# A change to a kernel

A Trainium2 kernel in raw Bass. Each change is traced through the code before it is run; then its result is given, and at the end why.

## The inputs

From the reference program:

~~~python
kernel_name = 'mk_flamingo_gated_d4_seqx_r4_1551c4'
~~~

The reference program's inputs, by name, type and shape:

~~~text
x: float32 [2, 1024, 256]
ctx_1024: float32 [2, 77, 256]
mask_BxS2_bf1: bool [2, 77]
g_xattn: float32 [4]
g_ffn: float32 [4]
L0_xattn_fm_w: float32 [16, 16]
L0_xattn_fm_b: float32 [16]
L0_xattn_fc_w: float32 [256, 512]
L0_xattn_fc_b: float32 [256]
L0_ffn_wg_red: float32 [16, 256]
L0_ffn_wg: float32 [8, 16]
L0_ffn_w1: float32 [8, 256, 1024]
L0_ffn_b1: float32 [8, 1024]
L0_ffn_w2: float32 [8, 1024, 256]
L0_ffn_b2: float32 [8, 256]
L1_xattn_W_lin: float32 [512, 256]
L1_xattn_b_lin: float32 [256]
L1_xattn_W_gate: float32 [512, 256]
L1_xattn_b_gate: float32 [256]
L1_ffn_gate_w: float32 [8, 256]
L1_ffn_w_gate: float32 [8, 256, 352]
L1_ffn_w_up: float32 [8, 256, 352]
L1_ffn_w_down: float32 [8, 352, 256]
L1_ffn_sw_gate: float32 [256, 352]
L1_ffn_sw_up: float32 [256, 352]
L1_ffn_sw_down: float32 [352, 256]
L1_ffn_shared_gate_w: float32 [1, 256]
L2_xattn_WQ: float32 [16, 256, 64]
L2_xattn_WK: float32 [16, 256, 64]
L2_xattn_WV: float32 [16, 256, 64]
L2_xattn_WO: float32 [1024, 256]
L2_ffn_w1: float32 [1024, 256]
L2_ffn_conv_w: float32 [1024, 1, 3]
L2_ffn_conv_b: float32 [1024]
L2_ffn_w2: float32 [256, 1024]
L3_xattn_g_x: float32 [256]
L3_xattn_b_x: float32 [256]
L3_xattn_g_l: float32 [256]
L3_xattn_b_l: float32 [256]
L3_xattn_Wq: float32 [256, 1024]
L3_xattn_Wkv: float32 [256, 2048]
L3_xattn_Wout: float32 [1024, 256]
L3_xattn_g_o: float32 [256]
L3_xattn_b_o: float32 [256]
L3_ffn_cn_w1: float32 [256, 256]
L3_ffn_cn_b1: float32 [256]
L3_ffn_cn_w2: float32 [256, 128]
L3_ffn_cn_b2: float32 [128]
L3_ffn_cn_w3: float32 [128, 64]
L3_ffn_cn_b3: float32 [64]
L3_ffn_cn_w4: float32 [64, 1]
L3_ffn_cn_b4: float32 [1]
L3_ffn_gc_w1: float32 [256, 128]
L3_ffn_gc_b1: float32 [128]
L3_ffn_gc_w2: float32 [128, 64]
L3_ffn_gc_b2: float32 [64]
L3_ffn_gc_w3: float32 [64, 1]
L3_ffn_gc_b3: float32 [1]
L3_ffn_adaptive_range: float32 [1]
~~~

## The kernel

This version passes the check below. Parts that the changes do not touch are left out, as marked.

~~~python
from contextlib import ExitStack
import numpy as np
import concourse.bass as bass
from concourse import mybir
F32 = mybir.dt.float32
BF16 = mybir.dt.bfloat16
U8 = mybir.dt.uint8
U32 = mybir.dt.uint32
ALU = mybir.AluOpType
ACT = mybir.ActivationFunctionType
AX = mybir.AxisListType
P = 128
B, S, D = 2, 1024, 256
T = B * S
# ... lines 15 to 20 stand in the diff
NG = 4
GC = HC // NG
# ... lines 23 to 28 left out
TS = 128
SUB = TS // P
SLOTS = {1: (T - E0) // TS + E0, 3: (2 * T - E1) // TS + E1}
NSL = max(SLOTS.values()) + 1
# ... lines 33 to 38 left out
MAGIC = float(3 * 2 ** 22)
NEG = -1.0e30
EPS_LN = 1e-5
ALL_STAGES = (0, 1, 2, 3, 4, 5, 6, 7)
def build(nc, A, out, stages=ALL_STAGES):
    ctx = ExitStack()
    with ctx:
        def sb(name, shape, dt=F32):
            return ctx.enter_context(nc.sbuf_tensor(name, shape, dt))
# ... lines 48 to 54 stand in the diff
        ident = sb("ident", [P, P])
        identb = sb("identb", [P, P], BF16)
        ones = sb("ones", [P, P])
        gates = sb("gates", [P, 8])
        tg = sb("tg", [P, 8])
        sgn = sb("sgn", [P, 4])
        lnst = sb("lnst", [P, NT, 6])
        lnmv = sb("lnmv", [P, NT, 2])
        lnve = sb("lnve", [P, NT])
        lnsd = sb("lnsd", [P, NT])
        lnrs = sb("lnrs", [P, NT])
        WE = sb("w_even", [P, 9216])
# ... lines 67 to 73 stand in the diff
        def cut(region, at, *shape, rows=P, dt=F32):
            n = int(np.prod(shape))
            words = n if dt == F32 else n // 2
            v = region[0:rows, at:at + words]
            if dt != F32:
                v = v.bitcast(dt)
            if len(shape) == 2:
                v = v.rearrange("p (a b) -> p a b", a=shape[0])
            if len(shape) == 3:
                v = v.rearrange("p (a b c) -> p a b c", a=shape[0], b=shape[1])
            return v
# ... lines 85 to 91 left out
        s0_qf = cut(AR, 0, NG, T)
# ... lines 93 to 97 left out
        s4_wo = cut(WE, 6144, 8, D)
        s4_caus = cut(WE, 8192, GC)
# ... lines 100 to 107 stand in the diff
        s1_bt = [cut(AR, 7168 + 8 * i, HID0 // P) for i in range(3)]
        s1_wgr = cut(AR, 8256, KD, 16)
        s1_xrt = cut(AR, 8288, T, rows=16)
# ... lines 111 to 116 left out
        s1_rwt = cut(AR, 10652, T, rows=E0)
        RT = 12704
        rt = [cut(AR, RT + 144 * i, NT, 9) for i in range(8)]
# ... lines 120 to 126 stand in the diff
        up_tri = cut(AR, RP, P)
        selc = cut(AR, RP + 128, NT, 8)
        rk = cut(AR, RP + 256, NT, 8)
        sc_ab = [cut(AR, RP + 384 + 128 * i, NT, 8) for i in range(2)]
        ex8 = [cut(AR, RP + 640 + 8 * i, 8) for i in range(6)]
        pos_f = cut(AR, RP + 688, 2, NT)
        pos_i = cut(AR, RP + 720, 2, NT).bitcast(U32)
        tmp8 = cut(AR, RP + 752, NT, 8)
        es_m = cut(AR, RP + 880, NSL, 8)
# ... lines 136 to 141 stand in the diff
        s2_t = cut(AR, 0, B, S, rows=C)
        s2_a = cut(AR, 2048, B, S, rows=C)
        s2_sq = cut(AR, 4096, S, rows=C)
        s2_wct = cut(AR, 5120, KD, T)
# ... lines 146 to 151 left out
        s3_w = [(cut(r, at, KD, 2 * I1), cut(r, at + 1408, 3, D)) for r, at in ((WO, 0), (WO, 2176), (WO, 4352), (otf, 0))]
# ... lines 153 to 160 left out
        s5_qt = cut(AR, 0, KD, T, dt=BF16)
        s5_srow = cut(AR, 2048, T)
        s5_y = cut(AR, 4096, HID2 // P, S)
        s5_q2f = [cut(WO, 6144 + HID2 * i, HID2) for i in range(2)]
# ... lines 165 to 171 stand in the diff
        s5_cw = cut(small, 256, HID2 // P, 4)
        s5_n = cut(small, 288, 16)
# ... lines 174 to 192 left out
        s6_ot = [cut(xnf, S * c, S) for c in range(4)] + [OT[:, c, :] for c in range(4)]
        s6_gb = cut(small, 400, 4, KD)
# ... lines 195 to 200 left out
        s6_both = bass.AP(tensor=at2.tensor, offset=at2.offset, ap=[at2.ap[0], [512 - C, 2], [1, C]])
# ... lines 202 to 212 left out
        s7_h1 = cut(AR, 0, KD, T)
        s7_h2 = cut(AR, 4096, T)
        s7_h3 = cut(AR, 6144, T, rows=64)
        s7_c = cut(AR, 8192, T)
# ... lines 217 to 219 left out
        s7_gh2 = cut(small, 524, B)
# ... lines 221 to 228 stand in the diff
        memset_done = sem("memset_done")
        dve_chain = sem("dve_chain")
        act_chain = sem("act_chain")
        wa_in = {s: sem(f"wa{s}_in") for s in (1, 3)}
        w_in = [sem(f"w{s}_in") for s in range(8)]
        ln_var, ln_std, ln_xn = sem("ln_var"), sem("ln_std"), sem("ln_xn")
# ... lines 235 to 238 left out
        we_in = {(s, i): sem(f"we{s}_{i}_in") for s, i in ((3, 1),)}
# ... lines 240 to 264 left out
        n7_mm, n7_act, n7_dve = sem("n7_mm"), sem("n7_act"), sem("n7_dve")
# ... lines 266 to 284 stand in the diff
            eng.wait_ge(stage_end, 4 * ends[s])
        ln_no = {}
# ... lines 287 to 298 stand in the diff
            n += 0 if s == 5 else 1
        at_no = {s: i for i, s in enumerate(x for x in stages if x in (0, 4))}
        gt_no = {s: i for i, s in enumerate(x for x in stages if x in (1, 3))}
# ... lines 302 to 316 left out
        def _(sp):
            def ld(dst, src, s):
                sp.dma_start(dst, src).then_inc(s, 16)
            for b in range(4):
                ld(X[:, 4 * b:4 * b + 4, :], A["x"].rearrange("(t p) d -> p t d", p=P)[:, 4 * b:4 * b + 4, :], const_in)
            ld(ident[:, :], A["c_ident"], const_in)
            ld(ones[:, :], A["c_ones"], const_in)
# ... lines 324 to 327 left out
            def before(s):
                i = stages.index(s)
                if i >= 2:
                    sp.wait_ge(stage_end, 4 * (i - 1))
            def now(s):
                i = stages.index(s)
                if i >= 1:
                    sp.wait_ge(stage_end, 4 * i)
            def vo_trip(s):
# ... lines 337 to 339 left out
                for u in range(4):
                    b, half = u // 2, u % 2
                    sp.wait_ge(vo_sb, B * H * a + 8 * (u + 1))
                    sp.dma_start(vo_dram[a, b, 8 * half:8 * half + 8].rearrange("h c d -> c h d"),
                                 vt[:, u % 2]).then_inc(vo_out[u], 16)
                for u in range(4):
                    sp.wait_ge(vo_out[u], 16 * (a + 1))
                for b in range(B):
                    flat = vo_dram[a, b].rearrange("h c d -> (h c) d")
                    sp.dma_start(VO[:, b, 0:NF - 1], flat[0:(NF - 1) * P].rearrange("(f p) d -> p f d", p=P)).then_inc(vo_in, 16)
                    sp.dma_start(VO[0:FL, b, NF - 1], flat[(NF - 1) * P:HC]).then_inc(vo_in, 16)
            def expert_tiles(st):
                top = 1 if st == 1 else 2
# ... lines 353 to 359 stand in the diff
                for i in range(SLOTS[st]):
                    q = i % nb
                    if i >= nb:
                        rows(i - nb + 3)
                        up = "mu_act" if st == 1 else "mu_mm"
                        sp.wait_ge(per[up, st], base[up, st] + n_up * (i - nb + 1))
                    elif st == 3 and i == nb - 1:
                        sp.wait_ge(dn_mm, dn_base[3] + NT)
                    e = sp.value_load(es_i[0:1, i:i + 1], min_val=0, max_val=7)
                    w1, w2 = per["w1_in", st, q], per["w2_in", st, q]
                    if st == 1:
                        ld(s1_w[q][0], A["s1_w1"][bass.ds(e, 1)].rearrange("e (k p) h -> (e p) k h", p=P), w1)
                        ld(s1_bt[q], A["s1_b1"][bass.ds(e, 1)].rearrange("e p m -> (e p) m"), w1)
                    else:
                        ld(s3_w[q][0], A["s3_wgu"][bass.ds(e, 1)].rearrange("e (k p) h -> (e p) k h", p=P), w1)
                    if i >= nb:
                        sp.wait_ge(per["md_mm", st], base["md_mm", st] + SUB * (i - nb + 1))
                    if st == 1:
                        ld(s1_w[q][1], A["s1_w2"][bass.ds(e, 1)].rearrange("e (m p) d -> (e p) m d", p=P), w2)
                    else:
# ... lines 380 to 392 stand in the diff
                    ld(s0_bd, A["s0_bd"].rearrange("u p m -> p u m"), w_in[0])
# ... lines 394 to 398 left out
                elif s == 1:
# ... lines 400 to 404 left out
                    ld(up_tri, A["c_tri"], wa_in[1])
                    ld(es_n[:, 0:24], A["c_n"], wa_in[1])
                    expert_tiles(1)
# ... lines 408 to 413 stand in the diff
                    ld(s3_w[3][1][0:96, 2], A["s3_wd"][E1, 256:I1], we_in[3, 1])
# ... lines 415 to 417 left out
                    ld(up_tri, A["c_tri"], wa_in[3])
                    ld(es_n[:, 0:24], A["c_n"], wa_in[3])
                    expert_tiles(3)
                elif s == 4:
                    ld(s4_wk, A["s4_wk"].rearrange("(k p) n -> p k n", p=P), w_in[4])
                    ld(s4_wv, A["s4_wv"].rearrange("(k p) n -> p k n", p=P), w_in[4])
# ... lines 424 to 429 stand in the diff
                    ld(s5_w2, A["s5_w2t"].rearrange("(m p) d -> p m d", p=P), w_in[5])
                    ld(s5_cw, A["s5_cw"], w_in[5])
                elif s == 6:
                    ld(s6_gb, A["s6_gb"], w_in[6])
# ... lines 434 to 439 left out
                elif s == 7:
                    for dst, src in ((s7_w1, A["s7_w1"].rearrange("(k p) n -> p k n", p=P)),
# ... lines 442 to 445 left out
                        ld(dst, src, w_in[7])
            sp.wait_ge(stage_end, 4 * len(stages))
            for b in range(4):
                sp.dma_start(out.rearrange("(t p) d -> p t d", p=P)[:, 4 * b:4 * b + 4, :], X[:, 4 * b:4 * b + 4, :]).then_inc(out_done, 16)
            sp.wait_ge(out_done, 64)
        @block.tensor
        def _(pe):
            def mm(o, lhsT, rhs, start=True, stop=True, **kw):
                return pe.matmul(o, lhsT, rhs, start=start, stop=stop, **kw)
            def layer_norm(n, tr):
                for g in range(4):
                    pe.wait_ge(ln_xn, NT * xn_no[n] + 4 * g + 4)
                    for k in range(KD):
                        for j in range(4):
                            last = pe.transpose(PS[:, 2 * g + k, j * P:(j + 1) * P], XN[:, 4 * g + j, k * P:(k + 1) * P], ident[:, :])
                        last.then_inc(ln_tr, 1)
                pe.wait_ge(ln_fa, 4 * (tr + 1))
                pe.wait_ge(ln_fv, 4 * (tr + 1))
# ... lines 464 to 526 left out
            def stage4():
# ... lines 528 to 539 left out
                for u in range(B * H):
# ... lines 541 to 544 left out
                    mm(PS[:, u % 4, 0:B * C], s4_wqt[r:r + 64, h // 2, kc * P:(kc + 1) * P], s4_kt[r:r + 64, h // 2]).then_inc(prep_mm, 1)
# ... lines 546 to 549 left out
                    mm(PS[0:C, 4 + u % 4, 0:D], s4_vt[r:r + 64, h // 2, b * C:(b + 1) * C], s4_wo[r:r + 64, h // 2]).then_inc(vo_mm, 1)
# ... lines 551 to 561 left out
            def places(st):
                pe.wait_ge(per["ps_sel", st], base["ps_sel", st] + 1)
                sel = selc.rearrange("p t e -> p (t e)")
                mm(PS[:, 4, 0:P], up_tri, sel)
                mm(PS[:, 4, P:2 * P], ones[:, :], sel).then_inc(per["ps_mm", st], 1)
            def expert_tiles(st):
                n_up = HID0 // P if st == 1 else 3
                wts = s1_w if st == 1 else s3_w
                def turn(i):
                    pe.wait_ge(per["xs_in", st, i % 2], base["xs_in", st, i % 2] + 16 * (i // 2 + 1))
                    if i >= 1:
                        pe.wait_ge(per["tx_sb", st], base["tx_sb", st] + i)
# ... lines 574 to 577 left out
                    last.then_inc(per["tx_mm", st], 1)
                turn(0)
                for i in range(SLOTS[st] + 1):
                    if i < SLOTS[st]:
                        q, w = i % 2, i % WBUF[st]
                        pe.wait_ge(per["w1_in", st, w], (32 if st == 1 else 16) * (i // WBUF[st] + 1))
                        pe.wait_ge(per["tx_sb", st], base["tx_sb", st] + i + 1)
                        for m in range(n_up):
                            u = n_up * i + m
                            if u >= 4:
                                pe.wait_ge(per["mu_act" if st == 1 else "mu_sb", st], base["mu_act" if st == 1 else "mu_sb", st] + u - 3)
                            if st == 1:
                                for k in range(KD):
                                    last = mm(PS[:, u % 4, 0:TS], wts[w][0][:, k, m * P:(m + 1) * P], mx_t[st][q][:, k], start=(k == 0), stop=(k == 1))
                            else:
                                rows = I1C[m]
                                for half in range(2):
                                    for k in range(KD):
                                        c0 = half * I1 + m * P
                                        last = mm(PS[0:rows, u % 4, half * TS:(half + 1) * TS], wts[w][0][:, k, c0:c0 + rows], mx_t[st][q][:, k],
                                                  start=(k == 0), stop=(k == 1))
                            last.then_inc(per["mu_mm", st], 1)
                        if i + 1 < SLOTS[st]:
                            turn(i + 1)
                    if i >= 1:
                        q, w = (i - 1) % 2, (i - 1) % WBUF[st]
                        pe.wait_ge(per["w2_in", st, w], (16 if st == 1 else 32) * ((i - 1) // WBUF[st] + 1))
                        pe.wait_ge(per["mu_act" if st == 1 else "mu_sb", st], base["mu_act" if st == 1 else "mu_sb", st] + n_up * i)
                        for j in range(SUB):
                            n = SUB * (i - 1) + j
                            if n >= 2:
                                pe.wait_ge(per["md_sb", st], base["md_sb", st] + n - 1)
# ... lines 610 to 612 left out
                                last = mm(PS[:, 4 + n % 2, 0:D], h[0:rows, m, j * P:(j + 1) * P], wts[w][1][0:rows, m], start=(m == 0), stop=(m == n_up - 1))
                            last.then_inc(per["md_mm", st], 1)
# ... lines 615 to 620 stand in the diff
                    last.then_inc(gt_mm, 1)
                pe.wait_ge(gv_sb, 1)
# ... lines 623 to 633 left out
                pe.wait_ge(per["pos_sb", 1], 1)
# ... lines 635 to 642 left out
            def stage3():
                layer_norm(ln_no[3], tr_no[3])
# ... lines 645 to 652 left out
                pe.wait_ge(per["pos_sb", 3], base["pos_sb", 3] + 1)
# ... lines 654 to 682 left out
            def stage2():
# ... lines 684 to 703 left out
                for t in range(NT):
# ... lines 705 to 707 left out
                    for k in range(4):
                        src = XNT if k < 2 else s2_wct
                        last = mm(PS[:, 6 + t % 2, :], src[:, k % 2, t * P:(t + 1) * P], s2_w[:, k], start=(k == 0), stop=(k == 3))
                    last.then_inc(x2_mm, 1)
            def stage5():
                pe.wait_ge(q5_n, 1)
                mm(PS[:, 0, 0:2], ones[:, :], s5_n[:, 0:2]).then_inc(q5_s, 1)
                for t in range(NT):
# ... lines 716 to 721 left out
                    mm(PS[:, 4 + t // 4, (t % 4) * P:(t % 4 + 1) * P], ones[:, :], s5_dg[t % 2]).then_inc(q5_tr, 1)
# ... lines 723 to 725 left out
                for b in range(B):
# ... lines 727 to 741 left out
                    for i in range(10):
# ... lines 743 to 758 left out
                        if i >= 2:
# ... lines 760 to 763 left out
                            for m in range(8):
# ... lines 765 to 771 stand in the diff
                        last = pe.transpose(PS[:, k, b * C:(b + 1) * C], s6_cn[:, b, k * P:(k + 1) * P], ident[0:C, 0:C])
# ... lines 773 to 816 left out
                def p_turn(u, i):
                    pe.wait_ge(a6_p, 2 * u + (1 if i < 2 else 2))
                    bank = bank_free((i, u))
                    src = s6_p[u % 2][i // 2]
# ... lines 821 to 889 left out
            def stage7():
# ... lines 891 to 902 left out
                for cyc in range(3):
                    base = 20 * cyc
                    for i in range(20):
# ... lines 906 to 914 left out
                        elif i < 12:
                            tb = i - 8
                            pe.wait_ge(n7_act, base + 2 * tb + 2)
                            for k in range(KD):
                                last = mm(o, s7_w2[:, k], s7_h1[:, k, tb * 512:(tb + 1) * 512], start=(k == 0), stop=(k == 1))
                        elif i < 16:
                            tb = i - 12
                            pe.wait_ge(n7_act, base + 8 + tb + 1)
                            last = mm(o[0:64], s7_w3, s7_h2[:, tb * 512:(tb + 1) * 512])
                        else:
                            tb = i - 16
                            pe.wait_ge(n7_act, base + 12 + tb + 1)
# ... lines 927 to 943 left out
        def _(act):
            chain = [0]
            def link(ins):
                chain[0] += 1
                ins.then_inc(act_chain, 1)
                act.wait_ge(act_chain, chain[0])
            def layer_norm(n, tr=None, gb=None):
                act.wait_ge(ln_var, n + 1)
                act.activation(lnsd[:, :], lnve[:, :], ACT.Sqrt).then_inc(ln_std, 1)
                if tr is None:
                    return
                for g in range(4):
                    act.wait_ge(ln_tr, 8 * tr + 2 * g + 1)
                    dst = XNT[:, 0, g * 512:(g + 1) * 512]
                    if gb is None:
                        act.activation(dst, PS[:, 2 * g, :], ACT.Copy).then_inc(ln_fa, 1)
                    else:
                        act.activation(dst, PS[:, 2 * g, :], ACT.Identity, bias=gb[:, 3, 0:1], scale=gb[:, 2, 0:1]).then_inc(ln_fa, 1)
# ... lines 962 to 991 left out
            def stage4():
                layer_norm(ln_no[4], tr_no[4])
                pb = 20 if 0 in stages else 0
                for n in range(16):
                    act.wait_ge(prep_mm, pb + n + 1)
                    act.activation((s4_kt, s4_vt)[n % 2][:, n // 2], PS[:, n % 8, 0:B * C], ACT.Copy).then_inc(prep_sb, 1)
# ... lines 998 to 1002 left out
            def stage1():
# ... lines 1004 to 1013 left out
                for i in range(SLOTS[1]):
# ... lines 1015 to 1017 left out
                    if i >= 2:
                        act.wait_ge(per["md_mm", 1], base["md_mm", 1] + SUB * (i - 1))
                    for m in range(M):
                        act.wait_ge(per["mu_mm", 1], base["mu_mm", 1] + M * i + m + 1)
                        act.activation(s1_h[q][:, m], PS[:, (M * i + m) % 4, 0:TS], ACT.Gelu, bias=s1_bt[w][:, m:m + 1]).then_inc(per["mu_act", 1], 1)
            def stage3():
# ... lines 1024 to 1035 left out
                for u in range(3 * SLOTS[3]):
                    rows = I1C[u % 3]
                    act.wait_ge(per["mu_mm", 3], base["mu_mm", 3] + u + 1)
                    if u >= 2:
                        act.wait_ge(per["mu_sb", 3], base["mu_sb", 3] + u - 1)
                    act.activation(s3_s[0:rows, u % 2, 0:TS], PS[0:rows, u % 4, 0:TS], ACT.Silu).then_inc(per["mu_act", 3], 1)
# ... lines 1042 to 1058 left out
            def stage5():
                layer_norm(ln_no[5])
# ... lines 1061 to 1088 left out
                                act.wait_ge(t5_o, u - 1)
                            act.activation(s5_q2t[:, u % 2], PS[:, u % 2, :].bitcast(BF16), ACT.Copy).then_inc(t5_q2t, 1)
# ... lines 1091 to 1099 stand in the diff
                    last = act.activation(s6_cnt[:, k], PS[:, k, 0:B * C], ACT.Identity, bias=s6_gb[:, 1, k:k + 1], scale=s6_gb[:, 0, k:k + 1])
                last.then_inc(cn6_f, 1)
# ... lines 1102 to 1122 left out
                for u in range(NU + 5):
# ... lines 1124 to 1146 left out
                    if even:
# ... lines 1148 to 1153 left out
                        if u >= 4 and (u // 2 - 2) % 32 >= 28:
# ... lines 1155 to 1157 left out
                            act.activation(lnsd[:, t:t + 2], lnve[:, t:t + 2], ACT.Sqrt).then_inc(o6_sd, 1)
# ... lines 1159 to 1195 left out
        def _(pool):
            if 0 in stages:
                pool.memset(s0_kfb, 0.0).then_inc(memset_done, 1)
            pool.memset(zero[:, :], 0.0).then_inc(memset_done, 1)
            pool.wait_ge(memset_done, 2 if 0 in stages else 1)
# ... lines 1201 to 1225 stand in the diff
                if s == 6:
                    pool.memset(WE[:, 8704:9012], 0.0).then_inc(z6_in, 1)
                    pool.memset(s6_mkb, 0.0).then_inc(z6_in, 1)
                    pool.wait_ge(g6_sb, 1)
                    pool.wait_ge(ln_xn, NT * (xn_no[ln_no[6]] + 1))
                    pool.tensor_tensor(X[:, :, :], X[:, :, :], s6_gob[:, 1].unsqueeze(1).broadcast_to([P, NT, D]), ALU.add).then_inc(x6_b, 1)
                meet(pool, s)
        @block.vector
        def _(dve):
            chain = [0]
            def link(ins):
# ... lines 1237 to 1250 stand in the diff
                    dve.tensor_scalar(XN[:, t, :], src[:, t, :], lnmv[:, t, 0:1], lnrs[:, t:t + 1], ALU.subtract, ALU.mult).then_inc(ln_xn, 1)
                if tr is None:
                    dve.wait_ge(ln_xn, NT * (xn_no[n] + 1))
                    return
                for g in range(4):
                    dve.wait_ge(ln_tr, 8 * tr + 2 * g + 2)
                    dst = XNT[:, 1, g * 512:(g + 1) * 512]
                    if gb is None:
                        dve.tensor_copy(dst, PS[:, 2 * g + 1, :]).then_inc(ln_fv, 1)
                    else:
                        dve.tensor_scalar(dst, PS[:, 2 * g + 1, :], gb[:, 2, 1:2], gb[:, 3, 1:2], ALU.mult, ALU.add).then_inc(ln_fv, 1)
# ... lines 1262 to 1271 left out
            def attention(s, gate):
# ... lines 1273 to 1279 left out
                for t in range(NT + 4):
# ... lines 1281 to 1302 left out
                    if 1 <= t <= NT:
# ... lines 1304 to 1307 left out
                        link(dve.tensor_reduce(at_sum[:, q], hc, AX.X, ALU.add))
                        link(dve.reciprocal(at_rec[:, q], at_sum[:, q]))
                        dve.tensor_tensor(hc, hc, at_rec[:, q].unsqueeze(2).broadcast_to([P, H, C]), ALU.mult).then_inc(at_p, 1)
            def stage0():
                layer_norm(ln_no[0], tr_no[0])
# ... lines 1313 to 1323 left out
                link(dve.tensor_scalar(s0_fcb, s0_fcb, tg[:, 0:1], None, ALU.mult))
# ... lines 1325 to 1331 stand in the diff
                link(dve.tensor_reduce(m, v, AX.X, ALU.max))
                link(dve.tensor_tensor(o, v, m.unsqueeze(2).broadcast_to([P, NT, 8]), ALU.is_equal))
                link(dve.tensor_tensor(o, o, rt_io[:, 0:8].unsqueeze(1).broadcast_to([P, NT, 8]), ALU.mult))
                link(dve.tensor_reduce(key, o, AX.X, ALU.max))
                link(dve.tensor_tensor(o, o, key.unsqueeze(2).broadcast_to([P, NT, 8]), ALU.is_equal))
            def probs(logits, n):
                v = rt[1][:, :, 0:8]
                link(dve.tensor_reduce(rt1[0], logits, AX.X, ALU.max))
                dve.tensor_tensor(v, logits, rt1[0].unsqueeze(2).broadcast_to([P, NT, 8]), ALU.subtract).then_inc(rt_x, 1)
                dve.wait_ge(rt_e, n)
                link(dve.tensor_reduce(rt1[1], v, AX.X, ALU.add))
                link(dve.reciprocal(rt1[2], rt1[1]))
                link(dve.tensor_tensor(v, v, rt1[2].unsqueeze(2).broadcast_to([P, NT, 8]), ALU.mult))
# ... lines 1345 to 1353 left out
            def places(st, sels):
                ns = SLOTS[st]
                dve.wait_ge(per["ps_mm", st], base["ps_mm", st] + 1)
# ... lines 1357 to 1361 left out
                link(dve.tensor_scalar(ex8[0], inc[:, NT - 1], (TS - 1) / 2.0, 1.0 / TS, ALU.add, ALU.mult))
# ... lines 1363 to 1367 left out
                link(dve.tensor_scalar(ex8[5], ex8[5], float(TS), None, ALU.mult))
                link(dve.tensor_tensor(rk, rk, ex8[5].unsqueeze(1).broadcast_to([P, NT, 8]), ALU.add))
                for j, sel in enumerate(sels):
                    link(dve.tensor_tensor(tmp8, rk, sel, ALU.mult))
                    link(dve.tensor_reduce(pos_f[:, j], tmp8, AX.X, ALU.add))
                    link(dve.tensor_copy(pos_i[:, j], pos_f[:, j]))
                link(dve.tensor_scalar(es_n[:, 24:NSL], es_n[:, 0:NSL - 24], 24.0, None, ALU.add))
                link(dve.tensor_tensor(es_m, end.unsqueeze(1).broadcast_to([P, NSL, 8]), es_n.unsqueeze(2).broadcast_to([P, NSL, 8]), ALU.is_le))
                link(dve.tensor_reduce(es_f, es_m, AX.X, ALU.add))
                link(dve.tensor_scalar(es_f, es_f, 7.0, None, ALU.min))
                dve.tensor_copy(es_i, es_f).then_inc(per["pos_sb", st], 1)
# ... lines 1379 to 1384 stand in the diff
                        if i >= 2:
                            dve.wait_ge(per["md_mm", st], base["md_mm", st] + SUB * (i - 1))
                        for m, rows in enumerate(I1C):
                            u = 3 * i + m
                            dve.wait_ge(per["mu_act", st], base["mu_act", st] + u + 1)
# ... lines 1390 to 1414 stand in the diff
                link(dve.tensor_scalar(s1_wgn[:, 2:3], s1_wgn[:, 1:2], 1e-4, None, ALU.max))
# ... lines 1416 to 1424 left out
                dve.tensor_copy(selc, rt[2][:, :, 0:E0]).then_inc(per["ps_sel", 1], 1)
                dve.tensor_tensor(rt[7][:, :, 0:E0], rt[2][:, :, 0:E0], rt1[3].unsqueeze(2).broadcast_to([P, NT, 8]), ALU.mult).then_inc(gt_sb, 1)
                places(1, [selc])
                for t in range(NT):
                    dve.wait_ge(dn_mm, t + 1)
                    dve.tensor_tensor(X[:, t, :], PS[:, 4 + t % 4, 0:D], X[:, t, :], ALU.add).then_inc(dn_add, 1)
                expert_tiles(1)
                combine(1, [rt1[3]])
            def stage3():
                layer_norm(ln_no[3], tr_no[3])
# ... lines 1435 to 1447 left out
                dve.tensor_tensor(selc, s1, s2, ALU.add).then_inc(per["ps_sel", 3], 1)
# ... lines 1449 to 1452 left out
                for i in range(NB + 1):
                    if i < NB:
                        if i >= 2:
                            dve.wait_ge(dn_mm, dn_base[3] + 4 * (i - 1))
                        for m, rows in enumerate(I1C):
# ... lines 1458 to 1460 left out
                    if i >= 1:
                        for j in range(4):
                            t = 4 * (i - 1) + j
                            dve.wait_ge(dn_mm, n + 1)
                            dve.scalar_tensor_tensor(out=X[:, t, :], in0=PS[:, 4 + n % 4, 0:D], scalar=rt[7][:, t, E1:E1 + 1], in1=X[:, t, :],
                                                     op0=ALU.mult, op1=ALU.add).then_inc(dn_add, 1)
                            n += 1
# ... lines 1468 to 1474 stand in the diff
                    a = s2_a[:, b, hb * 512:(hb + 1) * 512]
                    last = dve.tensor_tensor(a, PS[0:C, u, :], s2_t[:, b, hb * 512:(hb + 1) * 512], ALU.max)
                link(last)
                for b in range(B):
                    link(dve.tensor_tensor(s2_sq, s2_a[:, b], s2_a[:, b], ALU.mult))
                    link(dve.tensor_reduce(s2_n[0:C, b, 0:1], s2_sq, AX.X, ALU.add))
# ... lines 1481 to 1512 left out
            def stage5():
# ... lines 1514 to 1516 left out
                dve.tensor_reduce(s5_n[:, 1:2], s5_w2.rearrange("p k n -> p (k n)"), AX.X, ALU.add, apply_absolute_value=True).then_inc(q5_n, 1)
# ... lines 1518 to 1543 left out
                for b in range(B):
# ... lines 1545 to 1558 left out
                    for i in range(10):
                        t = 8 * b + i
                        if i < 8:
# ... lines 1562 to 1564 left out
                            link(dve.tensor_reduce(s5_m2[:, t:t + 1], ps, AX.X, ALU.max, apply_absolute_value=True))
# ... lines 1566 to 1573 left out
                        if i >= 2:
# ... lines 1575 to 1577 left out
                            dve.scalar_tensor_tensor(out=X[:, u, :], in0=PS[:, 2 + u % 2, 0:D], scalar=s5_o2[:, u:u + 1], in1=X[:, u, :],
                                                     op0=ALU.mult, op1=ALU.add).then_inc(t5_add, 1)
# ... lines 1580 to 1587 stand in the diff
                for b in range(B):
                    last = dve.bn_aggr(lnmv[0:C, b, :], lnst[0:C, b, :])
                link(last)
# ... lines 1591 to 1597 stand in the diff
                last.then_inc(cn6_x, 1)
                dve.wait_ge(z6_in, 2)
# ... lines 1600 to 1615 left out
                def normed(g):
                    t = 8 * (g // 32) + 2 * (g % 4)
                    dve.wait_ge(o6_mm, 4 * (g // 32) + g % 32 - 27)
                    for i in range(2):
                        last = dve.bn_stats(lnst[:, t + i, :], PS[:, 7, i * D:(i + 1) * D])
                    link(last)
                    for i in range(2):
                        last = dve.bn_aggr(lnmv[:, t + i, :], lnst[:, t + i, :])
                    link(last)
                    dve.tensor_scalar(lnve[:, t:t + 2], lnmv[:, t:t + 2, 1], EPS_LN, None, ALU.add)
                    for i in range(2):
                        last = dve.scalar_tensor_tensor(out=s6_z[g % 2][:, i], in0=PS[:, 7, i * D:(i + 1) * D], scalar=lnmv[:, t + i, 0:1],
# ... lines 1628 to 1640 left out
                for u in range(NU + 6):
                    even = u % 2 == 0
                    n, j = u // 8 + 1, u % 8
                    if even and 2 <= u <= NU:
# ... lines 1645 to 1649 left out
                        dve.tensor_copy(s6_rb[g % 2], s6_rc[:, g % 2].unsqueeze(2).broadcast_to([P, 4, DH])).then_inc(a6_rb, 1)
# ... lines 1651 to 1680 left out
            def stage7():
                layer_norm(ln_no[7], tr_no[7])
                dve.wait_ge(ln_fa, 4 * (tr_no[7] + 1))
                dve.wait_ge(ln_fv, 4 * (tr_no[7] + 1))
                dve.wait_ge(w_in[7], 16 * 8)
                link(dve.tensor_reduce(s7_mean, XNT[:, :, :].rearrange("p k (b n) -> p k b n", b=B), AX.X, ALU.add))
                dve.tensor_scalar(s7_g3b, ones[0:64, :], s7_g3, None, ALU.mult)
                dve.tensor_scalar(s7_w4b, ones[0:64, :], s7_w4, None, ALU.mult)
# ... lines 1689 to 1706 left out
                for t in range(NT):
                    dve.wait_ge(f7_tr, t + 1)
                    dve.scalar_tensor_tensor(out=X[:, t, :], in0=PS[:, t % 8, 0:D], scalar=tg[:, 7:8], in1=X[:, t, :], op0=ALU.mult, op1=ALU.add).then_inc(f7_add, 1)
            todo = {0: stage0, 1: stage1, 2: stage2, 3: stage3, 4: stage4, 5: stage5, 6: stage6, 7: stage7}
            dve.wait_ge(const_in, 16 * 10)
            dve.wait_ge(tanh_done, 1)
            dve.tensor_copy(identb[:, :], ident[:, :])
            dve.tensor_copy(onesb[:, :], ones[:, :])
            for s in stages:
                todo[s]()
                meet(dve, s)
def layouts(i):
    f = {k: np.asarray(v) for k, v in i.items()}
    a = {}
    a["x"] = f["x"].reshape(T, D)
    a["ctx"] = f["ctx_1024"]
    a["ctx_t"] = f["ctx_1024"].reshape(B * C, D).T
# ... lines 1724 to 1726 left out
    a["c_ones"] = np.ones((P, P), np.float32)
    half = np.repeat([1.0, -1.0], 16)
    sg = np.ones((P, 4), np.float32)
# ... lines 1730 to 1735 left out
    a["c_tri"] = np.triu(np.ones((P, P), np.float32), 1)
# ... lines 1737 to 1740 left out
    for u in range(2):
        for h in range(4):
            for s in range(2):
                bd[u, (4 * u + h) * 16:(4 * u + h + 1) * 16, h * 32 + s * 16:h * 32 + s * 16 + 16] = f["L0_xattn_fm_w"].T
# ... lines 1745 to 1799 left out
~~~

## The check

Each version is built for the chip and then run in the instruction-level simulator with its race detector on. The run must end, and the outputs must be finite and agree with the reference within bounds. A version can fail by a data race, a semaphore race, a deadlock, NaN or inf, wrong values, a read of memory that it has not written, or a refusal by the build. The simulator fills memory that was never written with NaN and refuses most reads of bytes that still belong to an earlier tile.

## Change 1, to the kernel above

~~~diff
--- before.py
+++ after.py
@@ -15,6 +15,7 @@
 NT = T // P
 NB = T // 512
 KD = D // P
+DX = D + 4
 C = 77
 H = 16
 HC = H * C
@@ -48,7 +49,8 @@
         def sem(name):
             return ctx.enter_context(nc.semaphore(name))
         X = sb("x_res", [P, NT, D])
-        XN = sb("xn_tok", [P, NT, D])
+        XNE = sb("xn_tok", [P, NT, DX])
+        XN, row_id = XNE[:, :, 0:D], XNE[:, :, D]
         XNT = sb("xn_feat", [P, KD, T])
         CT = sb("ctx_feat", [P, KD, B * C])
         CX = sb("ctx_tok", [C, B, D])
@@ -67,7 +69,7 @@
         WO = sb("w_odd", [P, 8192])
         AR = sb("arena", [P, 16384])
         small = sb("small", [P, 640])
-        zero = sb("zero_row", [P, D])
+        zero = sb("zero_row", [P, DX])
         onesb = sb("onesb", [P, P], BF16)
         OT = sb("out_feat", [P, 4, S])
         PS = ctx.enter_context(nc.psum_tensor("ps", [P, 8, 512], F32))
@@ -100,8 +102,8 @@
         s4_mk = cut(AR, 0, B, KD, HC)
         s4_vo = cut(AR, 4928, B, NF, D)
         SC4 = 4928 + 5120
-        s4_kt = cut(XN[:, :, :].rearrange("p a b -> p (a b)"), 0, 8, B * C)
-        s4_vt = cut(XN[:, :, :].rearrange("p a b -> p (a b)"), 1232, 8, B * C)
+        s4_kt = cut(XNE[:, :, :].rearrange("p a b -> p (a b)"), 0, 8, B * C)
+        s4_vt = cut(XNE[:, :, :].rearrange("p a b -> p (a b)"), 1232, 8, B * C)
         at_max, at_sum, at_rec = cut(small, 0, 2, H), cut(small, 32, 2, H), cut(small, 64, 2, H)
         s1_w = [(cut(r, at, KD, HID0), cut(r, at + 2048, HID0 // P, D)) for r, at in ((WO, 0), (WO, 4096), (WE, 0))]
         s1_h = [cut(AR, 2048 * i, HID0 // P, TS) for i in range(2)]
@@ -120,7 +122,7 @@
         rt1 = [cut(AR, RT + 144 * 8 + 16 * i, NT) for i in range(6)]
         rt_io = cut(AR, RT + 144 * 8 + 96, 16)
         XO = {1: 4096, 3: 9216}
-        mx_x = {st: [cut(AR, XO[st] + 512 * i, SUB, D) for i in range(2)] for st in (1, 3)}
+        mx_x = {st: [cut(AR, XO[st] + 512 * i, SUB, DX) for i in range(2)] for st in (1, 3)}
         mx_t = {st: [cut(AR, XO[st] + 1024 + 512 * i, KD, TS) for i in range(2)] for st in (1, 3)}
         mx_y = {st: [cut(AR, XO[st] + 2048 + 512 * i, SUB, D) for i in range(2)] for st in (1, 3)}
         RP = 13968
@@ -136,6 +138,8 @@
         es_f = cut(AR, RP + 880 + 8 * NSL, NSL)
         es_i = cut(AR, RP + 880 + 9 * NSL, NSL).bitcast(U32)
         es_n = cut(AR, RP + 880 + 10 * NSL, NSL)
+        es_t = cut(AR, RP + 880 + 11 * NSL, NSL).bitcast(U32)
+        rid_p = cut(AR, RP + 880 + 12 * NSL, 1)
         s3_y2 = cut(AR, 5120, NT, D)
         s2_w = cut(WE, 4096, 4, 512)
         s2_b = cut(WE, 6144, 512)
@@ -165,7 +169,7 @@
         s5_dg = [cut(AR, 5120 + P * i, P) for i in range(2)]
         s5_q2 = cut(AR, 13312, 2, HID2, dt=BF16)
         s5_q2t = cut(AR, 14336, 2, HID2, dt=BF16)
-        xnf = XN[:, :, :].rearrange("p a b -> p (a b)")
+        xnf = XNE[:, :, :].rearrange("p a b -> p (a b)")
         s5_q1f = [cut(AR, 4096 + D * i, D) for i in range(2)]
         s5_q1 = cut(AR, 4608, 2, D, dt=BF16)
         s5_hp = [cut(xnf, 1028 * i, S + 2) for i in range(2)]
@@ -221,8 +225,8 @@
         s7_gf = cut(small, 528, B)
         s7_cb = cut(small, 532, B)
         s7_ar6 = cut(small, 536, 3)
-        xs_dram = {st: nc.dram_tensor(f"expert_rows_in{st}", [SLOTS[st] * TS, D], F32).ap() for st in (1, 3)}
-        ys_dram = {st: nc.dram_tensor(f"expert_rows_out{st}", [SLOTS[st] * TS, D], F32).ap() for st in (1, 3)}
+        xs_dram = {st: nc.dram_tensor(f"expert_rows_in{st}", [SLOTS[st] * TS, DX], F32).ap() for st in (1, 3)}
+        yt_dram = {st: nc.dram_tensor(f"token_rows{st}", [1 + top * T, D], F32).ap() for st, top in ((1, 1), (3, 2))}
         vo_dram = nc.dram_tensor("vo_rows", [2, B, H, C, D], F32).ap()
         const_in = sem("const_in")
         stage_end = sem("stage_end")
@@ -266,19 +270,21 @@
         out_done = sem("out_done")
         per, base = {}, {}
         s1n = SLOTS[1] if 1 in stages else 0
-        left = {"ps_sel": s1n > 0, "ps_mm": s1n > 0, "pos_sb": s1n > 0, "xs_out": 16 * NT * (s1n > 0), "tx_mm": s1n, "tx_sb": s1n,
-                "mu_mm": 8 * s1n, "mu_act": 8 * s1n, "mu_sb": 0, "md_mm": SUB * s1n, "md_sb": SUB * s1n, "yg_in": 16 * NT * (s1n > 0)}
+        left = {"ps_sel": s1n > 0, "ps_mm": s1n > 0, "pos_sb": s1n > 0, "tx_mm": s1n, "tx_sb": s1n,
+                "mu_mm": 8 * s1n, "mu_act": 8 * s1n, "mu_sb": 0, "md_mm": SUB * s1n, "md_sb": SUB * s1n}
         for nm, v in left.items():
             per[nm, 1] = per[nm, 3] = sem(nm)
             base[nm, 1], base[nm, 3] = 0, int(v)
-        for nm, each in (("xs_in", 16), ("ys_out", 16)):
+        for nm, each in (("xs_in", 16), ("ys_out", 16 * SUB)):
             for i in range(2):
                 per[nm, 1, i] = per[nm, 3, i] = sem(f"{nm}{i}")
                 base[nm, 1, i], base[nm, 3, i] = 0, each * ((s1n + 1 - i) // 2)
         for st in (1, 3):
             for i in range(WBUF[st]):
                 per["w1_in", st, i], per["w2_in", st, i] = sem(f"w1_in{st}_{i}"), sem(f"w2_in{st}_{i}")
-        zero_out = sem("zero_out")
+        yg_in = {st: [sem(f"yg{st}_in{g}") for g in range(4)] for st in (1, 3)}
+        xs_out = {st: [sem(f"xs{st}_out{j}") for j in range(2)] for st in (1, 3)}
+        zero_out, rid_mm, rid_sb = sem("zero_out"), sem("rid_mm"), sem("rid_sb")
         ends = {s: i + 1 for i, s in enumerate(stages)}
         def meet(eng, s):
             eng.drain().then_inc(stage_end, 1)
@@ -287,12 +293,11 @@
         n = 0
         for s in stages:
             ln_no[s] = n
-            n += 1 if s != 6 else 3
+            n += 1 if s != 6 else 2
         xn_no, m = {}, 0
         for s in stages:
-            for j in range(2 if s == 6 else 1):
-                xn_no[ln_no[s] + j] = m
-                m += 1
+            xn_no[ln_no[s]] = m
+            m += 1
         tr_no, n = {}, 0
         for s in stages:
             tr_no[s] = n
@@ -353,7 +358,7 @@
                 n_up = HID0 // P if st == 1 else 3
                 def rows(i):
                     if i >= 2:
-                        sp.wait_ge(per["tx_mm", st], base["tx_mm", st] + i - 1)
+                        sp.wait_ge(per["tx_sb", st], base["tx_sb", st] + i - 1)
                     ld(mx_x[st][i % 2], xs_dram[st][i * TS:(i + 1) * TS].rearrange("(j p) d -> p j d", p=P), per["xs_in", st, i % 2])
                 sp.wait_ge(per["pos_sb", st], base["pos_sb", st] + 1)
                 nb = WBUF[st]
@@ -380,13 +385,22 @@
                         ld(s3_w[q][1][:, 0:2], A["s3_wd"][bass.ds(e, 1), 0:256].rearrange("e (m p) d -> (e p) m d", p=P), w2)
                         ld(s3_w[q][1][0:96, 2], A["s3_wd"][bass.ds(e, 1), 256:I1].rearrange("e p d -> (e p) d"), w2)
                     if i == 1:
-                        sp.wait_ge(per["xs_out", st], base["xs_out", st] + 16 * NT * top)
+                        for j in range(top):
+                            sp.wait_ge(xs_out[st][j], 16 * NT)
                         rows(0)
                         rows(1)
                     if i == nb - 1:
                         rows(2)
                 for i in range(SLOTS[st] - nb + 3, SLOTS[st]):
                     rows(i)
+            def token_rows(st):
+                for q in range(2):
+                    sp.wait_ge(per["ys_out", st, q], base["ys_out", st, q] + 16 * SUB * ((SLOTS[st] + 1 - q) // 2))
+                for g in range(4):
+                    for j in range(1 if st == 1 else 2):
+                        at = 1 + j * T + 512 * g
+                        dst = (XN if j == 0 else s3_y2)[:, 4 * g:4 * g + 4]
+                        ld(dst, yt_dram[st][at:at + 512].rearrange("(t p) d -> p t d", p=P), yg_in[st][g])
             for s in stages:
                 before(s)
                 if s == 0:
@@ -408,6 +422,7 @@
                 elif s == 2:
                     ld(s2_w, A["s2_w"].rearrange("(k p) n -> p k n", p=P), w_in[2])
                     ld(s2_b, A["s2_b"].partition_broadcast(P), w_in[2])
+                    token_rows(1)
                 elif s == 3:
                     ld(s3_w[3][0], A["s3_wgu"][E1].rearrange("(k p) h -> p k h", p=P), we_in[3, 1])
                     ld(s3_w[3][1][:, 0:2], A["s3_wd"][E1, 0:256].rearrange("(m p) d -> p m d", p=P), we_in[3, 1])
@@ -424,6 +439,7 @@
                     ld(s4_wqt, A["s4_wqt"].rearrange("(c p) d -> p c d", p=P), w_in[4])
                     ld(s4_wo, A["s4_wo"].rearrange("(c p) d -> p c d", p=P), w_in[4])
                     ld(s4_caus, A["c_caus"], w_in[4])
+                    token_rows(3)
                     vo_trip(4)
                 elif s == 5:
                     ld(s5_w1, A["s5_w1t"].rearrange("(k p) n -> p k n", p=P), w_in[5])
@@ -615,6 +631,7 @@
             def stage1():
                 layer_norm(ln_no[1], tr_no[1])
                 pe.wait_ge(wa_in[1], 16 * 6)
+                mm(PS[:, 6, 0:1], up_tri, ones[:, 0:1]).then_inc(rid_mm, 1)
                 for tb in range(NB):
                     for k in range(KD):
                         last = mm(PS[0:16, tb, :], s1_wgr[:, k], XNT[:, k, tb * 512:(tb + 1) * 512], start=(k == 0), stop=(k == 1))
@@ -765,7 +782,7 @@
                                 last = mm(PS[:, 2 + u % 2, 0:D], s5_q2t[:, u % 2, m * P:(m + 1) * P], s5_w2i[:, m], start=(m == 0), stop=(m == 7))
                             last.then_inc(t5_o, 1)
             def stage6():
-                layer_norm(ln_no[6] + 1, tr_no[6])
+                layer_norm(ln_no[6], tr_no[6])
                 pe.wait_ge(cn6_x, 1)
                 for k in range(KD):
                     for b in range(B):
@@ -1091,9 +1108,8 @@
             def stage6():
                 act.wait_ge(w_in[6], 16 * 7)
                 n0 = ln_no[6]
-                layer_norm(n0)
-                layer_norm(n0 + 1, tr_no[6], s6_gb)
-                act.wait_ge(ln_var, n0 + 3)
+                layer_norm(n0, tr_no[6], s6_gb)
+                act.wait_ge(ln_var, n0 + 2)
                 act.activation(lnsd[0:C, 0:B], lnve[0:C, 0:B], ACT.Sqrt).then_inc(ln_std, 1)
                 act.wait_ge(cn6_tr, 1)
                 for k in range(KD):
@@ -1201,25 +1217,23 @@
             zeroed = [st for st in (1, 3) if st in stages]
             for st in zeroed:
                 n = SLOTS[st] * SUB
-                pool.dma_start(xs_dram[st].rearrange("(p a) d -> p a d", p=P), zero[:, :].unsqueeze(1).broadcast_to([P, n, D])).then_inc(zero_out, 16)
+                pool.dma_start(xs_dram[st].rearrange("(p a) d -> p a d", p=P), zero[:, :].unsqueeze(1).broadcast_to([P, n, DX])).then_inc(zero_out, 16)
             def expert_tiles(st):
                 top = 1 if st == 1 else 2
                 pool.wait_ge(per["pos_sb", st], base["pos_sb", st] + 1)
                 pool.wait_ge(zero_out, 16 * len(zeroed))
-                for t in range(NT):
-                    for j in range(top):
-                        pool.indirect_dma_start(xs_dram[st], bass.IndirectOffsetOnAxis(ap=pos_i[:, j, t:t + 1], axis=0), XN[:, t, :], None)\
-                            .then_inc(per["xs_out", st], 16)
+                for j in range(top):
+                    if j == 1:
+                        pool.wait_ge(xs_out[st][0], 16 * NT)
+                        pool.tensor_scalar(row_id, row_id, float(T), None, ALU.add).then_inc(rid_sb, 1)
+                        pool.wait_ge(rid_sb, 2)
+                    for t in range(NT):
+                        pool.indirect_dma_start(xs_dram[st], bass.IndirectOffsetOnAxis(ap=pos_i[:, j, t:t + 1], axis=0), XNE[:, t, :], None)\
+                            .then_inc(xs_out[st][j], 16)
                 for i in range(SLOTS[st]):
                     pool.wait_ge(per["md_sb", st], base["md_sb", st] + SUB * (i + 1))
-                    pool.dma_start(ys_dram[st][i * TS:(i + 1) * TS].rearrange("(j p) d -> p j d", p=P), mx_y[st][i % 2]).then_inc(per["ys_out", st, i % 2], 16)
-                pool.wait_ge(per["ys_out", st, 0], base["ys_out", st, 0] + 16 * ((SLOTS[st] + 1) // 2))
-                pool.wait_ge(per["ys_out", st, 1], base["ys_out", st, 1] + 16 * (SLOTS[st] // 2))
-                for t in range(NT):
-                    for j in range(top):
-                        dst = XN[:, t, :] if j == 0 else s3_y2[:, t]
-                        pool.indirect_dma_start(dst, None, ys_dram[st], bass.IndirectOffsetOnAxis(ap=pos_i[:, j, t:t + 1], axis=0))\
-                            .then_inc(per["yg_in", st], 16)
+                    pool.indirect_dma_start(yt_dram[st], bass.IndirectOffsetOnAxis(ap=es_t[:, i:i + 1], axis=0), mx_y[st][i % 2][:, 0], None)\
+                        .then_inc(per["ys_out", st, i % 2], 16)
             for s in stages:
                 if s in (1, 3):
                     expert_tiles(s)
@@ -1237,14 +1251,18 @@
                 chain[0] += 1
                 ins.then_inc(dve_chain, 1)
                 dve.wait_ge(dve_chain, chain[0])
-            def layer_norm(n, tr=None, src=X, gb=None):
-                for t in range(NT):
-                    last = dve.bn_stats(lnst[:, t, :], src[:, t, :])
-                link(last)
+            def layer_norm(n, tr=None, src=X, gb=None, twice=False, stats=True):
+                if stats:
+                    for t in range(NT):
+                        last = dve.bn_stats(lnst[:, t, :], src[:, t, :])
+                    link(last)
                 for t in range(NT):
                     last = dve.bn_aggr(lnmv[:, t, :], lnst[:, t, :])
                 link(last)
-                dve.tensor_scalar(lnve[:, :], lnmv[:, :, 1], EPS_LN, None, ALU.add).then_inc(ln_var, 1)
+                if twice:
+                    dve.tensor_scalar(lnve[:, :], lnmv[:, :, 1], 1.0 + EPS_LN, EPS_LN * EPS_LN, ALU.mult, ALU.add).then_inc(ln_var, 1)
+                else:
+                    dve.tensor_scalar(lnve[:, :], lnmv[:, :, 1], EPS_LN, None, ALU.add).then_inc(ln_var, 1)
                 dve.wait_ge(ln_std, n + 1)
                 link(dve.reciprocal(lnrs[:, :], lnsd[:, :]))
                 for t in range(NT):
@@ -1325,7 +1343,7 @@
                 link(dve.tensor_tensor(X[:, :, :], X[:, :, :], s0_fcb.unsqueeze(1).broadcast_to([P, NT, D]), ALU.add))
                 attention(0, tg[:, 0:1])
             def stage4():
-                layer_norm(ln_no[4], tr_no[4])
+                layer_norm(ln_no[4], tr_no[4], stats=False)
                 vo_copies(4)
                 attention(4, tg[:, 2:3])
             def first_max(v, o, m, key):
@@ -1379,6 +1397,8 @@
             def expert_tiles(st):
                 for i in range(SLOTS[st] + 1):
                     if i == 0:
+                        dve.wait_ge(per["xs_in", st, 0], base["xs_in", st, 0] + 16)
+                        dve.tensor_copy(es_t[:, 0:1], mx_x[st][0][:, 0, D:D + 1])
                         dve.wait_ge(per["tx_mm", st], base["tx_mm", st] + 1)
                         dve.tensor_copy(mx_t[st][0].rearrange("p k n -> p (k n)"), PS[:, 6, 0:KD * TS]).then_inc(per["tx_sb", st], 1)
                     if i < SLOTS[st] and st == 3:
@@ -1390,25 +1410,33 @@
                             dve.tensor_tensor(s3_a[i % 2][0:rows, m, 0:TS], PS[0:rows, u % 4, TS:2 * TS], s3_s[0:rows, u % 2, 0:TS], ALU.mult).then_inc(per["mu_sb", st], 1)
                     if i + 1 < SLOTS[st]:
                         dve.wait_ge(per["tx_mm", st], base["tx_mm", st] + i + 2)
+                        dve.tensor_copy(es_t[:, i + 1:i + 2], mx_x[st][(i + 1) % 2][:, 0, D:D + 1])
                         dve.tensor_copy(mx_t[st][(i + 1) % 2].rearrange("p k n -> p (k n)"), PS[:, 6, 0:KD * TS]).then_inc(per["tx_sb", st], 1)
                     if i >= 1:
                         v = i - 1
                         if v >= 2:
-                            dve.wait_ge(per["ys_out", st, v % 2], base["ys_out", st, v % 2] + 16 * (v // 2))
+                            dve.wait_ge(per["ys_out", st, v % 2], base["ys_out", st, v % 2] + 16 * SUB * (v // 2))
                         for j in range(SUB):
                             n = SUB * v + j
                             dve.wait_ge(per["md_mm", st], base["md_mm", st] + n + 1)
                             dve.tensor_copy(mx_y[st][v % 2][:, j], PS[:, 4 + n % 2, 0:D]).then_inc(per["md_sb", st], 1)
             def combine(st, weights):
-                dve.wait_ge(per["yg_in", st], base["yg_in", st] + 16 * NT * len(weights))
-                for j, w in enumerate(weights):
-                    for t in range(NT):
-                        y = XN[:, t, :] if j == 0 else s3_y2[:, t]
-                        last = dve.scalar_tensor_tensor(out=X[:, t, :], in0=y, scalar=w[:, t:t + 1], in1=X[:, t, :], op0=ALU.mult, op1=ALU.add)
-                    link(last)
+                for g in range(4):
+                    dve.wait_ge(yg_in[st][g], 16 * len(weights))
+                    for j, w in enumerate(weights):
+                        for t in range(4 * g, 4 * g + 4):
+                            y = XN[:, t, :] if j == 0 else s3_y2[:, t]
+                            last = dve.scalar_tensor_tensor(out=X[:, t, :], in0=y, scalar=w[:, t:t + 1], in1=X[:, t, :], op0=ALU.mult, op1=ALU.add)
+                        link(last)
+                    for t in range(4 * g, 4 * g + 4):
+                        last = dve.bn_stats(lnst[:, t, :], X[:, t, :])
+                link(last)
             def stage1():
                 layer_norm(ln_no[1], tr_no[1])
                 dve.wait_ge(wa_in[1], 16 * 6)
+                dve.wait_ge(rid_mm, 1)
+                link(dve.tensor_scalar(rid_p, PS[:, 6, 0:1], 1.0, None, ALU.add))
+                dve.tensor_scalar(row_id, es_n[:, 0:NT], float(P), rid_p, ALU.mult, ALU.add).then_inc(rid_sb, 1)
                 link(dve.tensor_tensor(s1_wgsq, s1_wg, s1_wg, ALU.mult))
                 dve.tensor_reduce(s1_wgn[:, 0:1], s1_wgsq, AX.X, ALU.add).then_inc(gv_ss, 1)
                 dve.wait_ge(gv_n, 1)
@@ -1468,7 +1496,7 @@
                 expert_tiles(3)
                 combine(3, [rt1[0], rt1[1]])
             def stage2():
-                layer_norm(ln_no[2], tr_no[2])
+                layer_norm(ln_no[2], tr_no[2], stats=False)
                 for u in range(4):
                     b, hb = divmod(u, 2)
                     dve.wait_ge(x2_act, u + 1)
@@ -1580,8 +1608,7 @@
             def stage6():
                 dve.wait_ge(w_in[6], 16 * 7)
                 n0 = ln_no[6]
-                layer_norm(n0)
-                layer_norm(n0 + 1, tr_no[6], XN, s6_gb)
+                layer_norm(n0, tr_no[6], X, s6_gb, twice=True)
                 for b in range(B):
                     last = dve.bn_stats(lnst[0:C, b, :], CX[:, b, :])
                 link(last)
@@ -1591,7 +1618,7 @@
                 dve.tensor_scalar(lnve[0:C, 0:B], lnmv[0:C, 0:B, 1], EPS_LN, None, ALU.add).then_inc(ln_var, 1)
                 link(dve.tensor_copy(s6_mbf, s6_mb))
                 link(dve.tensor_scalar(s6_mbf, s6_mbf, -1.0, -NEG, ALU.add, ALU.mult))
-                dve.wait_ge(ln_std, n0 + 3)
+                dve.wait_ge(ln_std, n0 + 2)
                 link(dve.reciprocal(lnrs[0:C, 0:B], lnsd[0:C, 0:B]))
                 for b in range(B):
                     last = dve.tensor_scalar(s6_cn[:, b], CX[:, b, :], lnmv[0:C, b, 0:1], lnrs[0:C, b:b + 1], ALU.subtract, ALU.mult)
~~~

### Trace

**Step 1. Hunks in order.**
- `DX = D + 4` = 260. `XN` becomes `XNE` [P,16,260] with views `XN` (columns 0:256) and `row_id` (column 256). `zero` grows to 260.
- `s4_kt`, `s4_vt` and `xnf` are cut from flat `XNE`. `mx_x` takes DX columns. `es_t` and `rid_p` are new in AR.
- `xs_dram` rows are DX wide. `ys_dram` gives way to `yt_dram` [1+top*T, D].
- Semaphores: shared `xs_out` and `yg_in` are replaced by `xs_out[st][j]` and `yg_in[st][g]`; `rid_mm` and `rid_sb` are new; `ys_out` counts 16*SUB.
- Stage 6 has 2 layer-norm numbers instead of 3 and one `xn_no`.
- SP: `rows` waits on `tx_sb`; `token_rows` is new in branches 2 and 4.
- PE: one matmul into bank 6. ACT: one `layer_norm` fewer.
- Pool: scatters whole `XNE` rows, adds T to `row_id`, and scatters results by `es_t`.
- DVE: `stats` and `twice` options, `es_t` copies, grouped `combine` with `bn_stats`, `row_id` setup.

**Step 2. Space.** Words per partition: X 4096, XNE 4160, XNT 4096, CT 308, CX 512 give 13172. The tensors from ident to lnrs give 128+64+128+8+8+4+96+32+48 = 516. WE 9216, WO 8192, AR 16384, small 640, zero 260, onesb 64, OT 4096 give 38852. The total is 52540 words, 210160 bytes. The Trainium skill's SBUF page puts usable space at about 208 KiB, so about 2,600 bytes remain. The semaphore net is +12; the total is in unprinted lines.

**Step 3. AR cuts.** The slot counts are 2040//128+8 = 23 and 4088//128+8 = 39, with eight experts in each, so NSL = 40. `es_n` starts at 14848+400 = 15248, `es_t` at 15288 and `rid_p` at 15328, below 16384. The printed stage 1 and 3 buffers end earlier. `mx_x` needs 260 words in a 512-word pitch.

**Step 4. Are the ids right?** `up_tri` is `np.triu(...,1)`, so `up_tri.T @ ones` at output partition m counts k < m, which is m. `rid_p` = p+1. `row_id` = 128*t + p + 1, taking `c_n` as 0..23, which agrees with the `+24.0` extension. Token 128t+p is then fetched from row 1+512g onward. The sizes agree: row 4096 is the last of `yt_dram[3]`, and float32 is exact there.

**Step 5. Bank 6.** PE `layer_norm` used banks 6 and 7 for g = 3, but waits `ln_fa` and `ln_fv` before this matmul. The following gate matmuls go to banks 0-3. DVE reads bank 6 after `rid_mm` 1, before the `gv_ss` work; PE waits `gv_sb` before its unprinted part. The increment of `gv_sb` is not printed. The matmul uses start=True, so old bits do not matter. `rid_p` is linked before it serves as the pointer scalar.

**Step 6. Does `row_id` survive to stage 3?** Stage 1 and 2 normalisation, and `token_rows(1)`, write columns 0:256 only. `s4_kt` first overwrites the column in stage 4, `s5_hp` and `s6_ot` later. In stage 3 Pool waits `xs_out[3][0]` ≥ 256 before adding 2048, then waits `rid_sb` ≥ 2 (one from DVE, one from Pool). The j = 0 reads are complete and the j = 1 reads are fenced. For the first scatter, `pos_sb` is raised by a later DVE instruction behind many linked ones, so the `row_id` write is done.

**Step 7. `es_t` and input buffers.** Tile 0: DVE waits `xs_in` base+16, which only `rows(0)` can meet, because `rows(2)` needs `tx_sb` ≥ 1. Tile 1 is copied after `tx_mm` ≥ 2; PE had waited for that load. `rows(2)` overwrites buffer 0 after `tx_sb` 1, which follows the `es_t[:,0:1]` copy in DVE order. Middle: `rows(10)` waits 9, tile 8's copy. Last in stage 3: `rows(38)` waits 37, tile 36's copy. Pool reads `es_t[:,i]` after `md_sb` i+1, later than tile i's copy.

**Step 8. Can the new wait hang?** In stage 1, SP at i = 3 calls `rows(3)`, needing tile 1's copy, made in DVE iteration 0. That needs weights 0 only. In stage 3 `rows(k)` is reached at i = k+1, and needs DVE iteration k-3, whose weights are loaded. The output wait is fed by Pool, which waits only on `md_sb`. Nothing closes a cycle.

**Step 9. Return of the rows.** The base after stage 1 is 16*12 = 192 and 16*11 = 176; stage 3 adds 20 and 19 increments. `token_rows` waits for all of both, so every scatter has landed. SP gets there by `before(2)` = 4 and `before(4)` = 12, stages already finished, before DVE needs the data. Each `yg_in` gets 16 or 32, and DVE waits for that full sum. The `XN` scatter readers finished, as SP waited on `xs_out` at i = 1.

**Step 10. Padding rows.** Unwritten `xs_dram` rows are zero, so their id is 0 and many results go to row 0. Within one DMA, the DMA page says a repeated index keeps one writer's data. Row 0 is never fetched (`at = 1 + ...`). Across DMAs, are tiles v and v+1 ordered? DVE waits `ys_out` only for v-2, so two trailing empty tiles may write row 0 unordered. That is a true write overlap in a dead row. Values cannot suffer; whether the race detector resolves dynamic rows is not shown. The passing `xs_dram` scatters are unordered too but disjoint, so they do not settle it. This stays open.

**Step 11. Statistics.** `combine` runs `bn_stats` on X after the linked final add of each group, and nothing changes X before stages 2 and 4. The closing `link(last)` precedes `bn_aggr`.

**Step 12. Stage 6.** Applying the norm twice gives 1/sqrt(v + e(v+e)) = 1/sqrt(v(1+e)+e²), as `twice` writes. The numbers agree: ACT waits `ln_var` n0+1 and n0+2, DVE waits `ln_std` n0+2. Pool's X addition waits for all 16 `ln_xn`, after the last read of X by the norm. PE uses `ln_no[6]`, present in `xn_no`.

**Step 13. Weighing.** No certain fault follows from the printed lines. The riskiest new access is the scatter into `yt_dram`: useful rows are closed by `token_rows`' waits on both `ys_out` semaphores, while dummy row 0 keeps an unordered overlap. A pass is the forecast, with a reported data race as the main alternative.

Verdict before the run: it passes the check (chance of passing: 68 in 100).

### Result

The version read memory that it had not written, or went out of bounds.

~~~text
RuntimeError: Attempt to read data for sbuf tensor xn_tok (id: 7) accessed memory that's partially uninitialized
~~~

## Trying a fix

The message names a read of sbuf tensor `xn_tok` that is partially uninitialized. `DX = D + 4` gives each of its token rows 260 words. `XN` covers words 0 to 255 and `row_id` only word 256. In stage 1 the normalisation writes the first part and one `tensor_scalar` writes `row_id`, so words 257, 258 and 259 are still unwritten when Pool's scatter takes `XNE[:, t, :]`. The changed source of that `indirect_dma_start`, formerly `XN[:, t, :]`, sets the fault off; stage 3 uses the same call. A repair must write every padding word before the first scatter. Widening the `row_id` write to `XNE[:, :, D:DX]` does so for both stages, keeps full-row transfers, and adds no instruction or semaphore count. Only word 256 is read as an index.

~~~diff
--- before.py
+++ after.py
@@ -1437,5 +1437,5 @@
                 dve.wait_ge(rid_mm, 1)
                 link(dve.tensor_scalar(rid_p, PS[:, 6, 0:1], 1.0, None, ALU.add))
-                dve.tensor_scalar(row_id, es_n[:, 0:NT], float(P), rid_p, ALU.mult, ALU.add).then_inc(rid_sb, 1)
+                dve.tensor_scalar(XNE[:, :, D:DX], es_n[:, 0:NT].unsqueeze(2).broadcast_to([P, NT, DX - D]), float(P), rid_p, ALU.mult, ALU.add).then_inc(rid_sb, 1)
                 link(dve.tensor_tensor(s1_wgsq, s1_wg, s1_wg, ALU.mult))
                 dve.tensor_reduce(s1_wgn[:, 0:1], s1_wgsq, AX.X, ALU.add).then_inc(gv_ss, 1)
~~~

All 260 words of each row are now written before `pos_sb` lets Pool scatter, and nothing printed overwrites the padding before stage 4. Pool still adds T to word 256 alone, and `rid_sb` still reaches 2. No space is added. The new operand is a broadcast of the kind used elsewhere. The main remaining risk is the one step 10 left open: unordered writes of padding tiles to row 0 of `yt_dram`, which the first fault may have hidden. Chance of passing: 66 in 100.

The patched version failed with a data race.

~~~text
RaceCondition: Single-core race (core 0)
WRITE(token_rows1) without proper synchronization with prior op WRITE(token_rows1) that updates ys_out0 to 64, but this WRITE only waited on ys_out0 >= 48. Both are SDMA packets (numbered per (queue, engine) ring, over the whole run, in the order their producers registered them): prior is packets on SWDGE queue 0 (qPoolDynamic) engines 6,7,8,9,10,11,12,13,14,15 (#24 on engine 0); current is packets on SWDGE queue 0 (qPoolDynamic) engines 0,1,2,3,4,5,6,7,8,9,10,11,12,13,14,15 (#25 on engine 0): the two DMAs spray these bytes over their engines differently (or the simulator does not know which e [cut]
[cut]
~~~

### A second try, on top of the first

The first fault is gone: the uninitialized read no longer shows, and a race it hid does. It is the overlap that step 10 left open. The prior WRITE of `token_rows1` raises `ys_out0` from 48 to 64, so it is the fourth even scatter, tile 6. The current one knows only `ys_out0` at 48, which fits tile 7: DVE's wait for v = 6 supplied 48, and its wait for v = 7 is on `ys_out1`. Padding rows carry id 0, so both tiles can write row 0. Both sit on the Pool queue, yet spread over engines differently, and nothing orders writes across engines. The indirect scatter by `es_t` set this off. A repair must complete scatter i-1 before scatter i starts. Waiting on Pool covers every pair in both stages without more rows. The message is cut after the engine lists.

~~~diff
--- before.py
+++ after.py
@@ -1233,4 +1233,6 @@
                 for i in range(SLOTS[st]):
                     pool.wait_ge(per["md_sb", st], base["md_sb", st] + SUB * (i + 1))
+                    if i >= 1:
+                        pool.wait_ge(per["ys_out", st, (i - 1) % 2], base["ys_out", st, (i - 1) % 2] + 16 * SUB * ((i + 1) // 2))
                     pool.indirect_dma_start(yt_dram[st], bass.IndirectOffsetOnAxis(ap=es_t[:, i:i + 1], axis=0), mx_y[st][i % 2][:, 0], None)\
                         .then_inc(per["ys_out", st, i % 2], 16)
~~~

Tile 7 now waits for `ys_out0` at 64, tile 1 for 16, and stage 3's tile 38 for base plus 304 on `ys_out1`. Each scatter follows the previous one, so all pairs are ordered. Each awaited increment belongs to a DMA already issued, so no deadlock arises, and no count changes. Row 0 repeated inside one scatter remains, and no wait can order that; the reported pair spans two DMAs. Later stages, not yet reached, may hide another fault. Chance of passing: 72 in 100.

The patched version passed the check.

The run confirms both patches together, though not on a chip, and neither alone. The wait cures the overlap between scatters; it also orders pairs with disjoint rows, giving up the two scatters in flight that DVE's `v // 2` wait allowed. "A repair must write every padding word" is too strong, since only `D:D + 1` is used and a narrower transfer was possible; "must complete scatter i-1" likewise, since separate dummy rows would do. The second try also says flatly that the two DMAs spread over engines differently; the message offers that only as one of two readings, and one ring would not order the two writes either. The message names the tensor and the counts but no row; row 0 is inferred from the zero ids.

## Why change 1 failed

Two rules decide the case. Unwritten memory may not be read, as the check states; before the change the scatter took `XN[:, t, :]`, whose columns layer norm had all written. On a chip the pad would carry stale words into columns 257 to 259 of `mx_x`. The printed reader of the extra part takes only `D:D+1`. The transpose lines are not printed, but by the printed lines only the checker objects to this fault.

The second rule is that a completion wait is what orders the writes of two DMAs, whether they run on one ring or on different engines, as the Trainium skill's DMA page says. Before the change each tile had its own rows of `ys_dram`, so its writes needed no order among themselves. On a chip the overlap would disturb only row 0, which `token_rows` never fetches.

The trace in hindsight. The forecast was wrong. Step 1 wrote down both facts, `row_id` at column 256 and Pool scattering whole `XNE` rows, but no later step set them side by side. Step 6 asked only whether `row_id` survives, and step 3 checked only that 260 words fit the pitch. Counting writers gives 256 + 1 = 257 against 260 read. Step 13 is therefore false where it says that no certain fault follows from the printed lines.

Step 10 saw the second hazard but made it too narrow: any partly filled tile has padding rows with id 0, so two neighbouring tiles can write row 0 without trailing empty tiles. It also left open whether the race detector would report it; the first try's run shows that it does. The patched version orders them: for i = 1 and i = 2 the added wait asks for base + 16, each on the other parity.

To carry over. When a change pads a row and a DMA moves the whole padded row, count the columns that each view writes against the columns the DMA reads, pad columns included. When padding rows share one dummy destination, look for a completion wait between every two DMAs that may write it, even if nobody reads it, or give them separate rows.
